# A change to a kernel

A Trainium2 kernel in Tile. Each change is traced through the code before it is run; then its result is given, and at the end why.

## The inputs

From the reference program:

~~~python
kernel_name = 'mk_cond_seq_d1_seqx_r2_b22e02'
~~~

The reference program's inputs, by name, type and shape:

~~~text
x: float32 [2, 2048, 576]
cond_1152: float32 [2, 576]
L0_cond_W_qkv: float32 [576, 1728]
L0_cond_b_qkv: float32 [1728]
L0_cond_W_proj: float32 [576, 576]
L0_cond_b_proj: float32 [576]
L0_cond_W_fc1: float32 [576, 2304]
L0_cond_b_fc1: float32 [2304]
L0_cond_W_fc2: float32 [2304, 576]
L0_cond_b_fc2: float32 [576]
L0_cond_W_ada: float32 [576, 3456]
L0_cond_b_ada: float32 [3456]
~~~

## The kernel

This version passes the check below. Parts that the changes do not touch are left out, as marked.

~~~python
import math
from contextlib import ExitStack
import concourse.bass as bass
import concourse.tile as tile
from concourse import mybir
from concourse.bass import ds, ts
from concourse.masks import make_identity
from concourse._compat import with_exitstack
F32 = mybir.dt.float32
AF = mybir.ActivationFunctionType
ALU = mybir.AluOpType
AX = mybir.AxisListType
PSUM = bass.MemoryType.PSUM
DRAM = bass.MemoryType.DRAM
P = 128
EPS = 1e-06
@with_exitstack
def dit_block_kernel(
    ctx: ExitStack,
    tc: tile.TileContext,
    x: bass.AP,
    cond: bass.AP,
# ... lines 23 to 33 left out
):
    nc = tc.nc
    B, L, C = x.shape
    H = 16
    D = C // H
    FF = w_fc1.shape[1]
    SCALE = D ** (-0.5)
    KC = (C + P - 1) // P
    KL = C - (KC - 1) * P
    CP = KC * P
    QB = 512
    NQB = L // QB
    TB = QB // P
    HA = D + 1
    NF = FF // P
    C2 = C // 2
    HALF = L // 2
    NG = HALF // (2 * P)
    def seq(ins):
        return tc.keep_in_program_order(ins)
    def rows(kc):
        return P if kc < KC - 1 else KL + 1
    def pieces(w):
        return w[0 : (KC - 1) * P].rearrange("(kc p) n -> p kc n", p=P), w[(KC - 1) * P : C]
    const = ctx.enter_context(tc.tile_pool(name="const", bufs=1))
    scratch = ctx.enter_context(tc.tile_pool(name="scratch", bufs=1, space=DRAM))
    qk_d = [scratch.tile([2 * C, L], F32, name=f"qk_d{b}") for b in range(B)]
    v_d = [scratch.tile([L, H * HA], F32, name=f"v_d{b}") for b in range(B)]
    wpr_d = [scratch.tile([C + 1, C], F32, name=f"wpr_d{b}") for b in range(B)]
    w2_d = [scratch.tile([FF, C], F32, name=f"w2_d{b}") for b in range(B)]
    gb_d = [scratch.tile([C], F32, name=f"gb_d{b}") for b in range(B)]
    NB = B * NQB
    o_d = [scratch.tile([C, QB], F32, name=f"o_d{k}") for k in range(NB)]
    sum_d = [scratch.tile([H, QB], F32, name=f"sum_d{k}") for k in range(NB)]
    rec_d = [scratch.tile([H, QB], F32, name=f"rec_d{k}") for k in range(NB)]
    m_d = [scratch.tile([P, TB], F32, name=f"m_d{u}") for u in range(NB * H)]
    ident = const.tile([P, P], F32, name="ident")
    make_identity(nc, ident)
    qscale = const.tile([P, 1], F32, name="qscale")
    nc.vector.memset(qscale, 1.0)
    nc.vector.memset(qscale[0:64, :], SCALE)
    mod = const.tile([P, 4, KC, B], F32, name="mod")
    nc.vector.memset(mod, 0.0)
    nc.vector.memset(mod[KL : KL + 1, :, KC - 1, :], 1.0)
    def stats_of(pool, src, mv, name):
        st = pool.tile([P, 2, nc.vector.BN_STATS_DIM], F32, tag="st", name=f"st_{name}", bufs=4)
        for n in range(2):
            seq(nc.vector.bn_stats(out=st[:, n, :], in_=src[:, ts(n, C2)]))
        seq(nc.vector.bn_aggr(out=mv, in_=st))
    def rstd_of(pool, mvs, name):
        n = mvs.shape[1]
        rs = pool.tile([P, TB], F32, tag="rs", name=f"rs_{name}", bufs=2)
        y = rs[:, :n]
        v = pool.tile([P, TB], F32, tag="va", name=f"va_{name}", bufs=2)[:, :n]
        t = pool.tile([P, TB], F32, tag="te", name=f"te_{name}", bufs=2)[:, :n]
        whole = lambda a: a.bitcast(mybir.dt.int32)
        seq(nc.vector.tensor_scalar_add(v, mvs[:, :, 1], EPS))
        seq(nc.vector.tensor_single_scalar(whole(t), whole(v), 1, op=ALU.arith_shift_right))
# ... lines 92 to 96 left out
        for _ in range(3):
# ... lines 98 to 100 left out
        nm = pool.tile([P, TB], F32, tag="nm", name=f"nm_{name}", bufs=2)
# ... lines 102 to 106 left out
        return rs, nm
    def modulated(dst, pt, norm, kc, b, on_act):
        sc, sh = (mod[:, 2 * norm + i, kc, b : b + 1] for i in range(2))
        if on_act:
            seq(nc.scalar.activation(dst, pt, AF.Identity, bias=sh, scale=sc))
        else:
            seq(nc.vector.tensor_scalar(dst, pt, sc, sh, op0=ALU.mult, op1=ALU.add))
    with ExitStack() as front:
        enter = front.enter_context
        ps_w = enter(tc.tile_pool(name="ps_w", bufs=3, space=PSUM))
        ps_b = enter(tc.tile_pool(name="ps_b", bufs=2, space=PSUM))
        def wide(name):
            return ps_w.tile([P, 2, 512], F32, tag="w", name=name)
        def bank(name):
            return ps_b.tile([P, 512], F32, tag="b", name=name)
        evp = enter(tc.tile_pool(name="ev", bufs=4))
        wq_p = enter(tc.tile_pool(name="wqkv", bufs=1))
        hp = enter(tc.tile_pool(name="h", bufs=2))
        lnp = enter(tc.tile_pool(name="ln", bufs=4))
        ap = enter(tc.tile_pool(name="ada", bufs=1))
        awp = enter(tc.tile_pool(name="ada_w", bufs=2))
        wgp = enter(tc.tile_pool(name="wg", bufs=3))
        c_in = ap.tile([B, CP], F32, name="c_in")
        nc.vector.memset(c_in, 0.0)
        nc.vector.memset(c_in[:, C : C + 1], 1.0)
        c_raw = ap.tile([B, C], F32, name="c_raw")
        seq(nc.sync.dma_start(out=c_raw, in_=cond))
        def load_ada(part):
            cols = ts(part, C)
            wa = awp.tile([P, KC, C], F32, tag="wa", name=f"wa_{part}")
            main, last = pieces(w_ada)
            seq(nc.sync.dma_start(out=wa[:, 0 : KC - 1, :], in_=main[:, :, cols]))
            seq(nc.sync.dma_start(out=wa[0:KL, KC - 1, :], in_=last[:, cols]))
            seq(nc.sync.dma_start(out=wa[KL : KL + 1, KC - 1, :], in_=b_ada[cols].unsqueeze(0)))
            return wa
        def queries_keys_values(b, tb):
            mvs = lnp.tile([P, TB, nc.vector.BN_AGGR_DIM], F32, tag="mv", name=f"mv_{b}_{tb}", bufs=2)
            xts, xns = [], []
            for i in range(TB):
                xt = lnp.tile([P, C], F32, tag="xt", name=f"xt_{b}_{tb}_{i}", bufs=8)
# ... lines 147 to 152 left out
            for i in range(TB):
                xn = lnp.tile([P, CP], F32, tag="xn", name=f"xn_{b}_{tb}_{i}", bufs=6)
# ... lines 155 to 163 left out
            hT = hp.tile([P, KC, QB], F32, tag="hT", name=f"hT_{b}_{tb}")
# ... lines 165 to 170 left out
            for m in range(2 * C // P):
# ... lines 172 to 182 left out
                ev = evp.tile([P, QB], F32, tag="ev", name=f"ev_{b}_{tb}_{m}")
# ... lines 184 to 191 left out
            for i in range(TB):
# ... lines 193 to 205 left out
                vt = evp.tile([P, H, HA], F32, tag="vt", name=f"vt_{b}_{t}", bufs=3)
# ... lines 207 to 219 left out
        w_in = wq_p.tile([P, KC, 3 * C], F32, name="w_in")
        main, last = pieces(w_qkv)
# ... lines 222 to 230 left out
        pt = bank("pt_c")
        for kc in range(KC):
            seq(nc.tensor.transpose(pt[:, ts(kc, B)], c_in[:, ts(kc, P)], ident[:B, :B]))
        cT = ap.tile([P, KC, B], F32, name="cT")
        seq(nc.vector.tensor_copy(cT.rearrange("p k b -> p (k b)"), pt[:, 0 : KC * B]))
        c_bc = ap.tile([P, B, KC, P], F32, name="c_bc")
# ... lines 237 to 268 left out
        def gates(part, made):
            wa = was.pop(part)
            for b in range(B):
# ... lines 272 to 283 left out
                g = ap.tile([P, C], F32, name=f"gate_{part}_{b}")
# ... lines 285 to 291 left out
        def gated(jobs):
            ws = []
            def load(i):
                src, rows_, n = jobs[i][:3]
                w = wgp.tile([P, 3, C], F32, tag="wg_in", name=f"wgi_{i}")
                seq(nc.gpsimd.dma_start(out=w[:rows_, :n, :], in_=src))
                ws.append(w)
# ... lines 299 to 302 left out
            for i, (_, rows_, n, gs, dsts) in enumerate(jobs):
                if i + 2 < len(jobs):
                    load(i + 2)
                for b in range(B):
                    wg = wgp.tile([P, 3, C], F32, tag="wg", name=f"wg_{i}_{b}")
# ... lines 308 to 316 left out
        def later():
# ... lines 318 to 329 left out
            half = [ap.tile([P, C], F32, name=f"half_{b}") for b in range(B)]
            for b in range(B):
                seq(nc.vector.tensor_scalar_mul(half[b], g2[b], 0.5))
                r = ap.tile([1, C], F32, name=f"b2_{b}")
# ... lines 334 to 375 left out
        for _ in rest:
            pass
    NU = NB * H
    with ExitStack() as main_part:
        pool = lambda name, bufs, **kw: main_part.enter_context(
            tc.tile_pool(name=name, bufs=bufs, **kw)
        )
        ps_s = pool("ps_s", 2, space=PSUM)
        ps_f = pool("ps_f", 2, space=PSUM)
# ... lines 385 to 387 left out
        np_ = pool("n", 2)
        bp = pool("blk", 2)
        mp = pool("mlp", 2)
        xp = pool("xn", 4)
        class Unit:
            def __init__(self, u):
                self.u = u
                self.blk, self.h = divmod(u, H)
                self.b, self.qb = divmod(self.blk, NQB)
                self.es = {}
            def load_keys(self):
                u, b, h = self.u, self.b, self.h
                self.kT = kp.tile([P, HALF], F32, tag="kT", name=f"kT_{u}")
                self.qT = kp.tile([P, QB], F32, tag="qT", name=f"qT_{u}")
                for i in range(2):
                    at = ds(64 * i, D)
                    seq(
                        nc.sync.dma_start(
                            out=self.kT[at, :], in_=qk_d[b][ds(C + h * D, D), ts(i, HALF)]
                        )
                    )
                    seq(
                        nc.sync.dma_start(
                            out=self.qT[at, :], in_=qk_d[b][ds(h * D, D), ts(self.qb, QB)]
                        )
                    )
            def load_values(self):
                self.v = kp.tile([P, L // P * HA + 64 - HA], F32, tag="v", name=f"v_{self.u}")
                nt = L // P * HA
                seq(nc.vector.memset(self.v[:, nt:], 0.0))
                seq(
                    nc.sync.dma_start(
                        out=self.v[:, :nt].rearrange("p (t e) -> p t e", e=HA),
                        in_=v_d[self.b].rearrange("(t p) e -> p t e", p=P)[
                            :, :, ds(self.h * HA, HA)
                        ],
                    )
                )
            def scores(self, g):
                e = ep.tile([P, 2, 2, QB], F32, tag="e", name=f"e_{self.u}_{g}")
                self.es[g] = e
                tiles = []
                for j in range(2):
                    s = ps_s.tile([P, 2, 512], F32, tag="s", name=f"s_{self.u}_{g}_{j}")
                    for i in range(2):
                        at = ds(64 * i, D)
                        for c in range(2):
                            seq(
                                nc.tensor.matmul(
                                    s[ts(c, 64), i, :],
                                    lhsT=self.kT[at, ds((2 * g + j) * P + 64 * c, 64)],
                                    rhs=self.qT[at, :],
                                    start=True,
                                    stop=True,
                                )
                            )
                    tiles.append(s)
                return tiles
            def keep(self, g, tiles):
                for j, s in enumerate(tiles):
                    seq(nc.scalar.copy(self.es[g][:, j], s))
            def maxima(self, g):
                e = self.es[g].rearrange("p j i n -> p (j i n)")
                top = lambda out, x, y: seq(nc.vector.tensor_max(out, x, y))
                if g == 0:
                    return
                if g == 1:
                    self.acc = np_.tile([P, 4 * QB], F32, tag="acc", name=f"acc_{self.u}", bufs=1)
                    top(self.acc, self.es[0].rearrange("p j i n -> p (j i n)"), e)
                    return
                a = self.acc
                if g < NG - 1:
                    top(a, a, e)
                    return
                h = 2 * QB
                top(a[:, :h], a[:, :h], a[:, h:])
                top(a[:, :QB], a[:, :QB], a[:, QB:h])
                top(a[:, h:], e[:, :h], e[:, h:])
                top(a[:, h : h + QB], a[:, h : h + QB], a[:, h + QB :])
                self.am = a[:, :QB]
                top(self.am, a[:, :QB], a[:, h : h + QB])
            def turn(self):
                self.pt = bank(f"mt_{self.u}").rearrange("p (i n) -> p i n", i=TB)
                for i in range(TB):
                    seq(
                        nc.tensor.transpose(
                            self.pt[:, i, :],
                            self.am.rearrange("p (n i) -> p i n", i=TB)[:, i, :],
                            ident,
                        )
                    )
            def across(self):
                mx = np_.tile([P, TB], F32, tag="mx", name=f"mx_{self.u}")
                seq(nc.vector.tensor_reduce(out=mx, in_=self.pt, op=ALU.max, axis=AX.X))
                seq(nc.sync.dma_start(out=m_d[self.u], in_=mx))
                self.m = np_.tile([P, QB], F32, tag="m", name=f"m_{self.u}")
                flat = m_d[self.u].rearrange("p i -> (p i)")
                seq(nc.sync.dma_start(out=self.m, in_=flat.partition_broadcast(P)))
            def less(self, g):
                e = self.es[g].rearrange("p j i n -> p (j i) n")
                m = self.m.unsqueeze(1).to_broadcast([P, 4, QB])
                seq(nc.vector.tensor_sub(e, e, m))
            def exps(self, g):
                e = self.es[g].rearrange("p j i n -> p (j i n)")
                seq(nc.scalar.activation(e, e, AF.Exp))
            def weigh(self, g):
                if g == 0:
                    self.av = ps_v.tile([P, 2, 512], F32, tag="av", name=f"av_{self.u}")
                e = self.es.pop(g)
                for j in range(2):
                    for r in range(2):
                        for i in range(2):
                            c = 2 * g + j
                            seq(
                                nc.tensor.matmul(
                                    self.av[ts(i, 64), r, :],
                                    lhsT=self.v[ts(r, 64), ds((c + i * (HALF // P)) * HA, 64)],
                                    rhs=e[ts(r, 64), j, i, :],
                                    start=(c == 0),
                                    stop=(c == HALF // P - 1),
                                )
                            )
            def take(self):
                self.up = np_.tile([P, QB], F32, tag="up", name=f"up_{self.u}", bufs=1)
                seq(nc.scalar.copy(self.up, self.av[:, 0, :]))
                seq(nc.vector.tensor_add(self.up, self.up, self.av[:, 1, :]))
            def store(self):
                o = np_.tile([P, QB], F32, tag="o", name=f"o_{self.u}", bufs=1)
                seq(nc.scalar.copy(o[:HA, :], self.up[64 : 64 + HA, :]))
                seq(nc.vector.tensor_add(o[:HA, :], o[:HA, :], self.up[:HA, :]))
                seq(nc.sync.dma_start(out=o_d[self.blk][ts(self.h, D), :], in_=o[1:HA, :]))
                seq(nc.sync.dma_start(out=sum_d[self.blk][ds(self.h, 1), :], in_=o[0:1, :]))
        NT3 = 3
        state = {"wpr": None, "turn": 0}
        flat_rows = lambda t: t.rearrange("h (a x) -> (h a) x", x=H * QB // P)
        def bank(name):
            return ps_f.tile([P, 512], F32, tag="f", name=name)
        def room(name):
            if not state["busy"]:
                state["turn"] += 1
                if state["turn"] % 3:
                    t = ps_s.tile([P, 2, 512], F32, tag="s", name=name)
                    return [t[:, n, :] for n in range(2)]
            return [bank(f"{name}_{n}") for n in range(2)]
        def load_cols(key, w, bias, lo, n):
            t = mp.tile([P, KC, 2 * P], F32, tag="w1", name=f"w1_{key}_{lo}")
            main, last = pieces(w)
            cols = ds(lo, n)
            seq(nc.gpsimd.dma_start(out=t[:, 0 : KC - 1, :n], in_=main[:, :, cols]))
            seq(nc.gpsimd.dma_start(out=t[0:KL, KC - 1, :n], in_=last[:, cols]))
            seq(
                nc.gpsimd.dma_start(out=t[KL : KL + 1, KC - 1, :n], in_=bias[cols].unsqueeze(0))
            )
            return t
        def load_square(key, src):
            if state["wpr"] is None or state["wpr"][0] != key:
                t = bp.tile([P, KC, C], F32, tag="wpr", name=f"wpr_{key}", bufs=1)
                rest, bias = src
                main = rest[0 : (KC - 1) * P].rearrange("(kc p) n -> p kc n", p=P)
                seq(nc.gpsimd.dma_start(out=t[:, 0 : KC - 1, :], in_=main))
                seq(nc.gpsimd.dma_start(out=t[0:KL, KC - 1, :], in_=rest[(KC - 1) * P : C]))
                seq(nc.gpsimd.dma_start(out=t[KL : KL + 1, KC - 1, :], in_=bias))
                state["wpr"] = (key, t)
            return state["wpr"][1]
        def load_x(key, b, qb):
            xs = []
            for i in range(TB):
                t = bp.tile([P, C], F32, tag="x2", name=f"x2_{key}_{i}", bufs=6)
                seq(nc.gpsimd.dma_start(out=t, in_=x[b, ts(qb * TB + i, P), :]))
                xs.append(t)
            return xs
        def normed(key, xs, mvs):
            xns, by = [], []
            def make(lo, hi):
                if not by:
                    by.extend(rstd_of(bp, mvs, key))
                rs, nm = by
                for i in range(lo, hi):
                    xn = xp.tile([P, CP], F32, tag="xn", name=f"xn_{key}_{i}")
                    seq(nc.vector.memset(xn[:, C:CP], 0.0))
                    seq(
                        nc.scalar.activation(
                            xn[:, 0:C], xs[i], AF.Identity,
                            bias=nm[:, i : i + 1], scale=rs[:, i : i + 1],
                        )
                    )
                    xns.append(xn)
            half = TB // 2
            return xns, [lambda: make(0, half), lambda: make(half, TB)]
        def turned(key, xns, norm, b):
            h2 = bp.tile([P, KC, QB], F32, tag="big", name=f"h_{key}")
            state["h"] = h2
            for kc in range(0, KC, 2):
                n = min(2, KC - kc)
                pt = room(f"pt_{key}_{kc}")
                for j in range(n):
                    for i in range(TB):
                        seq(
                            nc.tensor.transpose(
                                pt[j][:, ts(i, P)], xns[i][:, ts(kc + j, P)], ident
                            )
                        )
                def take(kc=kc, n=n, pt=pt):
                    for j in range(n):
                        modulated(h2[:, kc + j, :], pt[j], norm, kc + j, b, True)
                yield 0.5 * n, take
        made = {}
        def tokens(b, tb):
            key = f"q{b}_{tb}"
            xs = load_x(key, b, tb)
            mvs = bp.tile([P, TB, nc.vector.BN_AGGR_DIM], F32, tag="mv", name=f"mv_{key}")
            yield
            yield
            for i in range(0, TB, 2):
                stats_of(bp, xs[i], mvs[:, i, :], f"{key}_{i}")
                stats_of(bp, xs[i + 1], mvs[:, i + 1, :], f"{key}_{i + 1}")
                yield
            made[key], steps = normed(key, xs, mvs)
            for f in steps:
                f()
                yield
        def projections(b, tb):
            key = f"q{b}_{tb}"
            wv = load_square("v", (w_qkv[:, 2 * C :], b_qkv[2 * C :].unsqueeze(0)))
            pairs = [(m, min(2, 2 * C // P - m)) for m in range(0, 2 * C // P, 2)]
            ws = {m: load_cols(key, w_qkv, b_qkv, m * P, n * P) for m, n in pairs[:2]}
            yield from turned(key, made.pop(key), 0, b)
            hT = state["h"]
            for at, (m, n) in enumerate(pairs):
                w = ws.pop(m)
                ev = mp.tile([P, 2, QB], F32, tag="gT", name=f"ev_{key}_{m}", bufs=5)
                for j in range(n):
                    if j == 0:
                        pq = room(f"pq_{key}_{m}") if not state["busy"] else [bank(f"pq_{key}_{m}")]
                    elif len(pq) == j:
                        pq.append(bank(f"pq_{key}_{m}_{j}"))
                    for kc in range(KC):
                        seq(
                            nc.tensor.matmul(
                                pq[j],
                                lhsT=w[: rows(kc), kc, ts(j, P)],
                                rhs=hT[: rows(kc), kc, :],
                                start=(kc == 0),
                                stop=(kc == KC - 1),
                            )
                        )
                    def take(m=m, n=n, j=j, src=pq[j], ev=ev):
                        by = SCALE if m + j < C // P else qscale if m + j == C // P else 1.0
                        seq(nc.scalar.activation(ev[:, j, :], src, AF.Copy, scale=by))
                        if j == n - 1:
                            to = qk_d[b][ds(m * P, n * P), ts(tb, QB)]
                            seq(
                                nc.gpsimd.dma_start(
                                    out=to.rearrange("(j p) q -> p j q", p=P), in_=ev[:, :n, :]
                                )
                            )
                    if j == n - 1 and at + 2 < len(pairs):
                        m2, n2 = pairs[at + 2]
                        ws[m2] = load_cols(key, w_qkv, b_qkv, m2 * P, n2 * P)
                    yield 4.27, take
            for i in range(TB):
                pv = room(f"pv_{key}_{i}")
                for n in range(2):
                    for kc in range(KC):
# ... lines 652 to 660 left out
                def take(i=i, pv=pv):
                    t = mp.tile([P, 2 * QB], F32, tag="gT", name=f"vt_{key}_{i}", bufs=5)
                    vt = t[:, : H * HA].rearrange("p (n h e) -> p n h e", n=2, h=H // 2)
                    seq(nc.vector.memset(vt[:, :, :, 0:1], 1.0))
                    for n in range(2):
                        src = pv[n][:, :C2].rearrange("p (h d) -> p h d", d=D)
                        seq(nc.scalar.copy(vt[:, n, :, 1:HA], src))
                    seq(
                        nc.gpsimd.dma_start(
                            out=v_d[b][ts(tb * TB + i, P), :], in_=t[:, : H * HA]
                        )
                    )
                if i == TB - 1 and tb == NQB - 1:
                    squares(0)
                yield 4.95, take
        outs = {}
        later = []
        def flush():
            for f in later:
                f()
            later.clear()
        def squares(k):
            b = k // NQB
            return load_square(f"p{b}", (wpr_d[b][0:C], wpr_d[b][C : C + 1]))
        def gather(k):
            sums = bp.tile([P, H * QB // P], F32, tag="sums", name=f"sums_{k}")
            seq(nc.gpsimd.dma_start(out=sums, in_=flat_rows(sum_d[k])))
            oT = bp.tile([P, KC, QB], F32, tag="big", name=f"oT_{k}")
# ... lines 689 to 703 left out
            for kc in range(KC + 2):
                if kc < KC:
                    m = P if kc < KC - 1 else KL
                    r = bp.tile([P, C], F32, tag="r", name=f"r_{k}_{kc}", bufs=3)[:, :QB]
                    f = kc * P
                    while f < kc * P + m:
                        n = min(D - f % D, kc * P + m - f)
                        seq(
# ... lines 712 to 722 left out
        begun = {}
        def load_w1(k, f):
            return load_cols(f"b{k}", w_fc1, b_fc1, f * P, 2 * P)
        def begin(k):
            b, qb = divmod(k, NQB)
            oT = outs.pop(k)
            wpr = squares(k)
            x2s = load_x(f"b{k}", b, qb)
            w1s = {f: load_w1(k, f) for f in (0, 2)}
            gb = bp.tile([P, C], F32, tag="r", name=f"gb_{k}", bufs=3)
            seq(nc.gpsimd.dma_start(out=gb, in_=gb_d[b].partition_broadcast(P)))
            mvs = bp.tile([P, TB, nc.vector.BN_AGGR_DIM], F32, tag="mv", name=f"mv2_{k}")
            xns, steps = normed(f"b{k}", x2s, mvs)
            begun[k] = (x2s, w1s, xns, steps, gb)
            for i in range(TB):
                po = room(f"po_{k}_{i}")
                for n in range(2):
                    for kc in range(KC):
                        seq(
                            nc.tensor.matmul(
                                po[n][:, :C2],
                                lhsT=oT[: rows(kc), kc, ts(i, P)],
                                rhs=wpr[: rows(kc), kc, ts(n, C2)],
                                start=(kc == 0),
                                stop=(kc == KC - 1),
                            )
                        )
                def residual(i=i, po=po):
                    for n in range(2):
                        to = x2s[i][:, ts(n, C2)]
                        seq(nc.vector.tensor_add(to, po[n][:, :C2], to))
                    stats_of(bp, x2s[i], mvs[:, i, :], f"2_{k}_{i}")
                yield 4.95, residual
            if k + 1 < NB and (k + 1) // NQB != b:
                squares(k + 1)
        def block(k):
            b, qb = divmod(k, NQB)
            if k not in begun:
                yield from begin(k)
                for f in begun[k][3]:
                    yield 0.0, f
            x2s, w1s, xns, _, gb = begun.pop(k)
            extra = [
                lambda i=i: seq(nc.vector.tensor_add(x2s[i], x2s[i], gb)) for i in range(TB)
            ]
            w2m = w2_d[b].rearrange("(f p) n -> p f n", p=P)
            w2s = {}
            def load_w2(f):
                t = mp.tile([P, 2, C], F32, tag="w2", name=f"w2_{k}_{f}", bufs=NF // NT3 // 2)
                seq(nc.gpsimd.dma_start(out=t, in_=w2m[:, f : f + 2, :]))
                w2s[f] = t
            for f in range(0, NF // NT3, 2):
                load_w2(f)
            yield from turned(f"b{k}", xns, 1, b)
            h2 = state["h"]
            per = NF // NT3
            gTs = {}
            def up_to(f):
                w1 = w1s.pop(f)
                gT = mp.tile([P, 2, QB], F32, tag="gT", name=f"gT_{k}_{f}", bufs=5)
                gTs[f] = gT
                pf = [] if state["busy"] else room(f"pf_{k}_{f}")
                for j in range(2):
                    if len(pf) == j:
                        pf.append(bank(f"pf_{k}_{f}_{j}"))
                    for kc in range(KC):
                        seq(
                            nc.tensor.matmul(
                                pf[j],
                                lhsT=w1[: rows(kc), kc, ts(j, P)],
                                rhs=h2[: rows(kc), kc, :],
                                start=(kc == 0),
                                stop=(kc == KC - 1),
                            )
                        )
                    def first(j=j, src=pf[j]):
                        seq(nc.scalar.copy(gT[:, j, :], src))
                        if j == 0:
                            if extra:
                                extra.pop(0)()
                            return
                        t = mp.tile([P, 2, QB], F32, tag="th", name=f"th_{k}_{f}", bufs=1)
                        seq(nc.scalar.activation(t, gT, AF.Square, scale=0.044715**0.5))
                        seq(
                            nc.vector.scalar_tensor_tensor(
                                t, t, 1.0, gT, op0=ALU.add, op1=ALU.mult
                            )
                        )
                        def second():
                            seq(nc.scalar.activation(t, t, AF.Tanh, scale=(2.0 / math.pi) ** 0.5))
                            seq(
                                nc.vector.scalar_tensor_tensor(
                                    gT, t, 1.0, gT, op0=ALU.add, op1=ALU.mult
                                )
                            )
                        later.append(second)
                    if j == 1 and f + 4 < NF:
                        w1s[f + 4] = load_w1(k, f + 4)
                    yield 4.27, first
            def down(part):
                f0 = part * per
                for i in range(TB):
                    py = room(f"py_{k}_{part}_{i}")
                    for n in range(2):
                        for j in range(per):
                            f = f0 + j
                            seq(
                                nc.tensor.matmul(
                                    py[n][:, :C2],
                                    lhsT=gTs[f - f % 2][:, f % 2, ts(i, P)],
                                    rhs=w2s[f - f % 2][:, f % 2, ts(n, C2)],
                                    start=(j == 0),
                                    stop=(j == per - 1),
                                )
                            )
                    def add(i=i, py=py):
                        for n in range(2):
                            to = x2s[i][:, ts(n, C2)]
                            seq(nc.vector.tensor_add(to, py[n][:, :C2], to))
                        if part == NT3 - 1:
                            seq(
                                nc.gpsimd.dma_start(
                                    out=out[b, ts(qb * TB + i, P), :], in_=x2s[i]
                                )
                            )
                    if i == TB - 1:
                        for f in range(f0 + per, min(NF, f0 + 2 * per), 2):
                            load_w2(f)
                    yield 5.94, add
            for f in range(0, NF, 2):
                yield from up_to(f)
                if f and f % per == 0:
                    yield from down(f // per - 1)
            flush()
            last = down(NT3 - 1)
            yield next(last)
            yield next(last)
            steps = []
            if len(work) > 1 and work[1][2] == k + 1 and work[1][0] is None:
                yield from begin(k + 1)
                steps = list(begun[k + 1][3])
            for cost, add in last:
                def both(add=add, f=steps.pop(0) if steps else None):
                    add()
                    if f is not None:
                        f()
                yield cost, both
        units = [Unit(u) for u in range(NU)]
        AHEAD = NG + 3
        RATE = 2.66
        work = [[tokens(1, tb), projections(1, tb), None] for tb in range(NQB)]
        credit = 12.0
        state["busy"] = True
        units[0].load_keys()
        while work[0][0] is not None:
            if next(work[0][0], 0) == 0:
                work[0][0] = None
        def advance():
            for item in work[:2]:
                if item[0] is not None:
                    if next(item[0], 0) == 0:
                        item[0] = None
                    return
        def fill(floor):
            nonlocal credit
            credit = min(credit + RATE, 20.0)
            advance()
            while work and credit > floor:
                if work[0][0] is not None:
                    break
                step = next(work[0][1], None)
                if step is None:
                    work.pop(0)
                    continue
                credit -= step[0]
                return step
            return 0.0, None
        turning = None
        for G in range(-AHEAD, NU * NG + 1):
# ... lines 902 to 908 left out
            if tiles:
                units[su].keep(sg, tiles)
            cost, done = fill(-8.0 if G < 0 or g % 2 == 0 else RATE)
            lu, lg = divmod(G + 1, NG)
            if 0 <= G + 1 < NU * NG:
                units[lu].less(lg)
                units[lu].exps(lg)
            if tiles:
                units[su].maxima(sg)
                if sg == NG - 1:
                    turning = units[su]
            flush()
            if done is not None:
                done()
            if 0 <= G < NU * NG:
                units[u].weigh(g)
            if turning is not None and sg != NG - 1:
                turning.turn()
                turning.across()
                turning = None
            if 0 <= G < NU * NG and g == NG - 1:
                units[u].take()
                def store(done=units[u]):
                    done.store()
                    if done.h == H - 1:
                        k = done.blk
                        work.append([gather(k), block(k), k])
                later.append(store)
        state["busy"] = False
        while work:
# ... lines 939 to 942 left out
            _, done = fill(0.0)
            if done is not None:
                done()
_INS = [
    "x",
# ... lines 948 to 959 left out
_OUTS = [((2, 2048, 576), "float32")]
def kernel(**inputs):
# ... lines 962 to 968 left out
    for name in _INS:
        a = _np.ascontiguousarray(inputs[name])
        arrays[f"in_{name}_dram"] = a
        args.append(
            nc.dram_tensor(
# ... lines 974 to 976 left out
    for i, (shape, dtype) in enumerate(_OUTS):
        dt = _mybir.dt.from_np(_np.dtype(dtype))
        args.append(nc.dram_tensor(f"out_{i}_dram", shape, dt, kind="ExternalOutput").ap())
# ... lines 980 to 985 left out
~~~

## The check

Each version is built for the chip and then run in the instruction-level simulator with its race detector on. The run must end, and the outputs must be finite and agree with the reference within bounds. A version can fail by a data race, a semaphore race, a deadlock, NaN or inf, wrong values, a read of memory that it has not written, or a refusal by the build. The simulator fills memory that was never written with NaN and refuses most reads of bytes that still belong to an earlier tile. Tile gives a tile its slot at its first write; tiles of one tag take their slots in the order in which the code first writes them, while other ready work may be reordered; a deadlock over slots is found when the kernel is built.

## Change 1, to the kernel above

~~~diff
--- before.py
+++ after.py
@@ -447,25 +447,18 @@
                 for j, s in enumerate(tiles):
                     seq(nc.scalar.copy(self.es[g][:, j], s))
             def maxima(self, g):
-                e = self.es[g].rearrange("p j i n -> p (j i n)")
+                one, two = (self.es[g][:, j].rearrange("p i n -> p (i n)") for j in range(2))
                 top = lambda out, x, y: seq(nc.vector.tensor_max(out, x, y))
                 if g == 0:
-                    return
-                if g == 1:
-                    self.acc = np_.tile([P, 4 * QB], F32, tag="acc", name=f"acc_{self.u}", bufs=1)
-                    top(self.acc, self.es[0].rearrange("p j i n -> p (j i n)"), e)
+                    self.acc = np_.tile([P, 2 * QB], F32, tag="acc", name=f"acc_{self.u}", bufs=1)
+                    top(self.acc, one, two)
                     return
                 a = self.acc
-                if g < NG - 1:
-                    top(a, a, e)
-                    return
-                h = 2 * QB
-                top(a[:, :h], a[:, :h], a[:, h:])
-                top(a[:, :QB], a[:, :QB], a[:, QB:h])
-                top(a[:, h:], e[:, :h], e[:, h:])
-                top(a[:, h : h + QB], a[:, h : h + QB], a[:, h + QB :])
-                self.am = a[:, :QB]
-                top(self.am, a[:, :QB], a[:, h : h + QB])
+                top(a, a, one)
+                top(a, a, two)
+                if g == NG - 1:
+                    self.am = a[:, :QB]
+                    top(self.am, a[:, :QB], a[:, QB:])
             def turn(self):
                 self.pt = bank(f"mt_{self.u}").rearrange("p (i n) -> p i n", i=TB)
                 for i in range(TB):
@@ -522,13 +515,13 @@
         flat_rows = lambda t: t.rearrange("h (a x) -> (h a) x", x=H * QB // P)
         def bank(name):
             return ps_f.tile([P, 512], F32, tag="f", name=name)
-        def room(name):
+        def room(name, n=2):
             if not state["busy"]:
                 state["turn"] += 1
                 if state["turn"] % 3:
                     t = ps_s.tile([P, 2, 512], F32, tag="s", name=name)
-                    return [t[:, n, :] for n in range(2)]
-            return [bank(f"{name}_{n}") for n in range(2)]
+                    return [t[:, i, :] for i in range(2)]
+            return [bank(f"{name}_{i}") for i in range(n)]
         def load_cols(key, w, bias, lo, n):
             t = mp.tile([P, KC, 2 * P], F32, tag="w1", name=f"w1_{key}_{lo}")
             main, last = pieces(w)
@@ -552,7 +545,7 @@
         def load_x(key, b, qb):
             xs = []
             for i in range(TB):
-                t = bp.tile([P, C], F32, tag="x2", name=f"x2_{key}_{i}", bufs=6)
+                t = bp.tile([P, C], F32, tag="x2", name=f"x2_{key}_{i}", bufs=8)
                 seq(nc.gpsimd.dma_start(out=t, in_=x[b, ts(qb * TB + i, P), :]))
                 xs.append(t)
             return xs
@@ -576,21 +569,18 @@
             return xns, [lambda: make(0, half), lambda: make(half, TB)]
         def turned(key, xns, norm, b):
             h2 = bp.tile([P, KC, QB], F32, tag="big", name=f"h_{key}")
-            state["h"] = h2
-            for kc in range(0, KC, 2):
-                n = min(2, KC - kc)
-                pt = room(f"pt_{key}_{kc}")
-                for j in range(n):
-                    for i in range(TB):
-                        seq(
-                            nc.tensor.transpose(
-                                pt[j][:, ts(i, P)], xns[i][:, ts(kc + j, P)], ident
-                            )
-                        )
-                def take(kc=kc, n=n, pt=pt):
-                    for j in range(n):
-                        modulated(h2[:, kc + j, :], pt[j], norm, kc + j, b, True)
-                yield 0.5 * n, take
+            def piece(kc):
+                pt = room(f"pt_{key}_{kc}", 1)[0]
+                for i in range(TB):
+                    seq(nc.tensor.transpose(pt[:, ts(i, P)], xns[i][:, ts(kc, P)], ident))
+                return 0.5, lambda: modulated(h2[:, kc, :], pt, norm, kc, b, True)
+            return h2, [lambda kc=kc: piece(kc) for kc in range(KC)]
+        lights = []
+        ready = {}
+        def lit():
+            while lights:
+                cost, take = lights.pop(0)()
+                yield cost if lights else 1.0, take
         made = {}
         def tokens(b, tb):
             key = f"q{b}_{tb}"
@@ -611,41 +601,15 @@
             wv = load_square("v", (w_qkv[:, 2 * C :], b_qkv[2 * C :].unsqueeze(0)))
             pairs = [(m, min(2, 2 * C // P - m)) for m in range(0, 2 * C // P, 2)]
             ws = {m: load_cols(key, w_qkv, b_qkv, m * P, n * P) for m, n in pairs[:2]}
-            yield from turned(key, made.pop(key), 0, b)
-            hT = state["h"]
-            for at, (m, n) in enumerate(pairs):
-                w = ws.pop(m)
-                ev = mp.tile([P, 2, QB], F32, tag="gT", name=f"ev_{key}_{m}", bufs=5)
-                for j in range(n):
-                    if j == 0:
-                        pq = room(f"pq_{key}_{m}") if not state["busy"] else [bank(f"pq_{key}_{m}")]
-                    elif len(pq) == j:
-                        pq.append(bank(f"pq_{key}_{m}_{j}"))
-                    for kc in range(KC):
-                        seq(
-                            nc.tensor.matmul(
-                                pq[j],
-                                lhsT=w[: rows(kc), kc, ts(j, P)],
-                                rhs=hT[: rows(kc), kc, :],
-                                start=(kc == 0),
-                                stop=(kc == KC - 1),
-                            )
-                        )
-                    def take(m=m, n=n, j=j, src=pq[j], ev=ev):
-                        by = SCALE if m + j < C // P else qscale if m + j == C // P else 1.0
-                        seq(nc.scalar.activation(ev[:, j, :], src, AF.Copy, scale=by))
-                        if j == n - 1:
-                            to = qk_d[b][ds(m * P, n * P), ts(tb, QB)]
-                            seq(
-                                nc.gpsimd.dma_start(
-                                    out=to.rearrange("(j p) q -> p j q", p=P), in_=ev[:, :n, :]
-                                )
-                            )
-                    if j == n - 1 and at + 2 < len(pairs):
-                        m2, n2 = pairs[at + 2]
-                        ws[m2] = load_cols(key, w_qkv, b_qkv, m2 * P, n2 * P)
-                    yield 4.27, take
-            for i in range(TB):
+            if key not in ready:
+                ready[key] = turned(key, made.pop(key), 0, b)
+                lights.extend(ready[key][1])
+            last = tb == NQB - 1
+            yield from lit()
+            hT = ready.pop(key)[0]
+            def next_ready():
+                return len(work) > 1 and work[1][0] is None
+            def values(i):
                 pv = room(f"pv_{key}_{i}")
                 for n in range(2):
                     for kc in range(KC):
@@ -658,7 +622,7 @@
                                 stop=(kc == KC - 1),
                             )
                         )
-                def take(i=i, pv=pv):
+                def take():
                     t = mp.tile([P, 2 * QB], F32, tag="gT", name=f"vt_{key}_{i}", bufs=5)
                     vt = t[:, : H * HA].rearrange("p (n h e) -> p n h e", n=2, h=H // 2)
                     seq(nc.vector.memset(vt[:, :, :, 0:1], 1.0))
@@ -670,9 +634,56 @@
                             out=v_d[b][ts(tb * TB + i, P), :], in_=t[:, : H * HA]
                         )
                     )
-                if i == TB - 1 and tb == NQB - 1:
-                    squares(0)
-                yield 4.95, take
+                return 4.95, take
+            if last:
+                for i in range(TB):
+                    step = values(i)
+                    if i == TB - 1:
+                        squares(0)
+                    yield step
+            steps = []
+            for at, (m, n) in enumerate(pairs):
+                w = ws.pop(m)
+                ev = mp.tile([P, 2, QB], F32, tag="gT", name=f"ev_{key}_{m}", bufs=5)
+                for j in range(n):
+                    pq = room(f"pq_{key}_{m}_{j}", 1)[0]
+                    for kc in range(KC):
+                        seq(
+                            nc.tensor.matmul(
+                                pq,
+                                lhsT=w[: rows(kc), kc, ts(j, P)],
+                                rhs=hT[: rows(kc), kc, :],
+                                start=(kc == 0),
+                                stop=(kc == KC - 1),
+                            )
+                        )
+                    def take(m=m, n=n, j=j, src=pq, ev=ev, f=steps.pop(0) if steps else None):
+                        by = SCALE if m + j < C // P else qscale if m + j == C // P else 1.0
+                        seq(nc.scalar.activation(ev[:, j, :], src, AF.Copy, scale=by))
+                        if j == n - 1:
+                            to = qk_d[b][ds(m * P, n * P), ts(tb, QB)]
+                            seq(
+                                nc.gpsimd.dma_start(
+                                    out=to.rearrange("(j p) q -> p j q", p=P), in_=ev[:, :n, :]
+                                )
+                            )
+                        if f is not None:
+                            f()
+                    if j == n - 1 and at + 2 < len(pairs):
+                        m2, n2 = pairs[at + 2]
+                        ws[m2] = load_cols(key, w_qkv, b_qkv, m2 * P, n2 * P)
+                    yield 4.27, take
+                if last and at + 3 == len(pairs) and next_ready():
+                    yield from begin(0)
+                    steps = list(begun[0][1])
+            if last:
+                return
+            for i in range(TB):
+                yield values(i)
+                if i == 0 and next_ready():
+                    to = f"q{b}_{tb + 1}"
+                    ready[to] = turned(to, made.pop(to), 0, b)
+                    lights.extend(ready[to][1])
         outs = {}
         later = []
         def flush():
@@ -704,7 +715,7 @@
             for kc in range(KC + 2):
                 if kc < KC:
                     m = P if kc < KC - 1 else KL
-                    r = bp.tile([P, C], F32, tag="r", name=f"r_{k}_{kc}", bufs=3)[:, :QB]
+                    r = bp.tile([P, QB], F32, tag="r", name=f"r_{k}_{kc}", bufs=3)
                     f = kc * P
                     while f < kc * P + m:
                         n = min(D - f % D, kc * P + m - f)
@@ -728,12 +739,9 @@
             oT = outs.pop(k)
             wpr = squares(k)
             x2s = load_x(f"b{k}", b, qb)
-            w1s = {f: load_w1(k, f) for f in (0, 2)}
-            gb = bp.tile([P, C], F32, tag="r", name=f"gb_{k}", bufs=3)
-            seq(nc.gpsimd.dma_start(out=gb, in_=gb_d[b].partition_broadcast(P)))
             mvs = bp.tile([P, TB, nc.vector.BN_AGGR_DIM], F32, tag="mv", name=f"mv2_{k}")
             xns, steps = normed(f"b{k}", x2s, mvs)
-            begun[k] = (x2s, w1s, xns, steps, gb)
+            begun[k] = (x2s, steps, xns)
             for i in range(TB):
                 po = room(f"po_{k}_{i}")
                 for n in range(2):
@@ -759,12 +767,10 @@
             b, qb = divmod(k, NQB)
             if k not in begun:
                 yield from begin(k)
-                for f in begun[k][3]:
+                for f in begun[k][1]:
                     yield 0.0, f
-            x2s, w1s, xns, _, gb = begun.pop(k)
-            extra = [
-                lambda i=i: seq(nc.vector.tensor_add(x2s[i], x2s[i], gb)) for i in range(TB)
-            ]
+            x2s, _, xns = begun.pop(k)
+            w1s = {f: load_w1(k, f) for f in (0, 2)}
             w2m = w2_d[b].rearrange("(f p) n -> p f n", p=P)
             w2s = {}
             def load_w2(f):
@@ -773,32 +779,38 @@
                 w2s[f] = t
             for f in range(0, NF // NT3, 2):
                 load_w2(f)
-            yield from turned(f"b{k}", xns, 1, b)
-            h2 = state["h"]
+            if k not in ready:
+                ready[k] = turned(f"b{k}", xns, 1, b)
+                lights.extend(ready[k][1])
+            yield from lit()
+            h2 = ready.pop(k)[0]
+            gb = xp.tile([P, CP], F32, tag="xn", name=f"gb_{k}")[:, :C]
+            seq(nc.gpsimd.dma_start(out=gb, in_=gb_d[b].partition_broadcast(P)))
+            extra = [
+                lambda i=i: seq(nc.vector.tensor_add(x2s[i], x2s[i], gb)) for i in range(TB)
+            ]
             per = NF // NT3
             gTs = {}
             def up_to(f):
                 w1 = w1s.pop(f)
                 gT = mp.tile([P, 2, QB], F32, tag="gT", name=f"gT_{k}_{f}", bufs=5)
                 gTs[f] = gT
-                pf = [] if state["busy"] else room(f"pf_{k}_{f}")
                 for j in range(2):
-                    if len(pf) == j:
-                        pf.append(bank(f"pf_{k}_{f}_{j}"))
+                    pf = room(f"pf_{k}_{f}_{j}", 1)[0]
                     for kc in range(KC):
                         seq(
                             nc.tensor.matmul(
-                                pf[j],
+                                pf,
                                 lhsT=w1[: rows(kc), kc, ts(j, P)],
                                 rhs=h2[: rows(kc), kc, :],
                                 start=(kc == 0),
                                 stop=(kc == KC - 1),
                             )
                         )
-                    def first(j=j, src=pf[j]):
+                    def first(j=j, src=pf):
                         seq(nc.scalar.copy(gT[:, j, :], src))
                         if j == 0:
-                            if extra:
+                            if f and extra:
                                 extra.pop(0)()
                             return
                         t = mp.tile([P, 2, QB], F32, tag="th", name=f"th_{k}_{f}", bufs=1)
@@ -853,25 +865,26 @@
                 yield from up_to(f)
                 if f and f % per == 0:
                     yield from down(f // per - 1)
-            flush()
-            last = down(NT3 - 1)
-            yield next(last)
-            yield next(last)
             steps = []
             if len(work) > 1 and work[1][2] == k + 1 and work[1][0] is None:
                 yield from begin(k + 1)
-                steps = list(begun[k + 1][3])
-            for cost, add in last:
+                steps = list(begun[k + 1][1])
+            flush()
+            ahead = bool(steps)
+            for i, (cost, add) in enumerate(down(NT3 - 1)):
                 def both(add=add, f=steps.pop(0) if steps else None):
                     add()
                     if f is not None:
                         f()
                 yield cost, both
+                if i == 1 and ahead:
+                    ready[k + 1] = turned(f"b{k + 1}", begun[k + 1][2], 1, (k + 1) // NQB)
+                    lights.extend(ready[k + 1][1])
         units = [Unit(u) for u in range(NU)]
         AHEAD = NG + 3
         RATE = 2.66
         work = [[tokens(1, tb), projections(1, tb), None] for tb in range(NQB)]
-        credit = 12.0
+        credit = -50.0
         state["busy"] = True
         units[0].load_keys()
         while work[0][0] is not None:
@@ -887,7 +900,8 @@
             nonlocal credit
             credit = min(credit + RATE, 20.0)
             advance()
-            while work and credit > floor:
+            cost, dones = 0.0, []
+            while work and credit > floor and len(dones) < 2 and cost < 1.0:
                 if work[0][0] is not None:
                     break
                 step = next(work[0][1], None)
@@ -895,9 +909,9 @@
                     work.pop(0)
                     continue
                 credit -= step[0]
-                return step
-            return 0.0, None
-        turning = None
+                cost += step[0]
+                dones.append(step[1])
+            return cost, dones
         for G in range(-AHEAD, NU * NG + 1):
             u, g = divmod(G, NG)
             su, sg = divmod(G + AHEAD, NG)
@@ -908,24 +922,31 @@
             tiles = units[su].scores(sg) if su < NU else None
             if tiles:
                 units[su].keep(sg, tiles)
-            cost, done = fill(-8.0 if G < 0 or g % 2 == 0 else RATE)
+            cu, cg = divmod(G - 1 + AHEAD, NG)
+            chain = cg == NG - 1 and 0 <= cu < NU
+            cost, dones = fill(99.0 if chain else -99.0 if G < 0 or g % 2 == 0 else RATE)
+            if g % 2 and not dones:
+                for _ in range(1 if chain else 2):
+                    if lights:
+                        cost, done = lights.pop(0)()
+                        credit -= cost
+                        dones.append(done)
             lu, lg = divmod(G + 1, NG)
+            if tiles and lg == 0:
+                units[su].maxima(sg)
             if 0 <= G + 1 < NU * NG:
                 units[lu].less(lg)
                 units[lu].exps(lg)
-            if tiles:
-                units[su].maxima(sg)
-                if sg == NG - 1:
-                    turning = units[su]
-            flush()
-            if done is not None:
-                done()
             if 0 <= G < NU * NG:
                 units[u].weigh(g)
-            if turning is not None and sg != NG - 1:
-                turning.turn()
-                turning.across()
-                turning = None
+            if chain:
+                units[cu].turn()
+                units[cu].across()
+            if tiles and lg != 0:
+                units[su].maxima(sg)
+            flush()
+            for done in dones:
+                done()
             if 0 <= G < NU * NG and g == NG - 1:
                 units[u].take()
                 def store(done=units[u]):
@@ -940,8 +961,10 @@
             flush()
             while work[0][0] is not None:
                 advance()
-            _, done = fill(0.0)
-            if done is not None:
+            _, dones = fill(0.0)
+            if lights and not dones[0:1]:
+                dones.append(lights.pop(0)()[1])
+            for done in dones:
                 done()
 _INS = [
     "x",
~~~

### Trace

1. The hunks in order.
- `maxima`: "acc" shrinks from `[P, 4 * QB]` to `[P, 2 * QB]`, and both j halves are folded at every g.
- `room`: gains a count n.
- `load_x`: tag "x2" goes from 6 to 8 bufs.
- `turned`: returns h2 ("big") and a list of pieces; `lights`, `ready` and `lit` are new.
- `projections`: the last tb runs values first, then pairs, with `begin(0)` inside; other tbs prepare the next turn.
- `gather`: r becomes `[P, QB]`.
- `begin`/`block`: the w1 loads move into `block`; gb moves from tag "r" to tag "xn"; extras start at f=2.
- Tail of `block`: `begin(k + 1)` comes before the last `down`, and lights are queued after i == 1.
- `fill`: up to two steps per call; credit starts at -50.
- Main loop: `chain` replaces `turning`, and maxima, weigh and turn are reordered.

Gather, projections and the main loop are partly left out. FF = 4C = 2304 is assumed, giving NF=18. From C=576 and L=2048: KC=5, KL=64, TB=4, NQB=4, NG=4, AHEAD=7.

2. Does `maxima` still cover all scores? `one` and `two` are `[128, 1024]` views of es[g][:, 0] and es[g][:, 1], contiguous in (i n). g=0 writes acc = max(one, two); g=1..3 fold both; g=3 folds the two i halves into `a[:, :QB]`. All 16 pieces (4 g, 2 j, 2 i) are included, and every read lies inside 2*QB. Each `tensor_max` has SBUF inputs starting at partition 0. Closed.

3. Is "acc", with one buffer, overwritten before `turn` reads it? Unit u has sg=0 at G=4u-7 and sg=3 at G=4u-4. `chain` needs (G+6)%4 == 3, so its turn is at G=4u-3. The next unit's g=0 is also at G=4(u+1)-7=4u-3. In that trip lg=(G+1)%4=2, so maxima runs under `if tiles and lg != 0`, after `units[cu].turn()`. The new acc write therefore follows every old reader. The early maxima occurs only at G≡3, where sg=2. At G=-7, cu=-1 and `0 <= cu` excludes it. The last unit's chain falls at G=4*127-3, inside the range. Closed.

4. Is `m` ready before `less`? Unit u's first less is at G=4u-1, two trips after across at 4u-3. "m" has two buffers: m_u is read through G=4u+2 and m_{u+1} is written at 4u+1, so at most two are live. Closed.

5. Can the two "f" banks be oversubscribed? While busy, a light or a pq/pf takes one, and a pv/po/py takes two but costs at least 4.95, so `cost < 1.0` ends the fill. Two lights take two. At a chain trip floor=99 exceeds the cap of 20, so fill takes no step; at most one light is popped (one bank) and `mt` takes the other. `across` reads mt immediately, and the light's take runs in that trip's dones. Every bank therefore has its reader emitted before the next trip. With `busy` false, `room` uses "s" or "f", and scores no longer use "s". Closed.

6. Can a matmul read h2 before the last take is emitted? `lit` yields `cost if lights else 1.0`, so the last piece makes cost at least 1 and stops fill; its take runs in the same trip. A light popped by the main loop is appended to that trip's dones. `ready.pop(key)[0]` is reached only after `lights` is empty, at the earliest in the next fill. Each piece binds kc by `lambda kc=kc` and has its own pt. Closed.

7. "big" has two buffers. During non-last projections hT_tb and hT_{tb+1} are live; gather is not yet in `work[:2]`. During tb=3, hT_3 and oT_0 are live. Block k has h2_k and oT_{k+1}; after `begin(k + 1)` has emitted its po matmuls and all up_to matmuls have been emitted, h2_{k+1} can take a slot. gather(k+2) starts only after block k leaves `work`. If oT_{k+1} precedes h2_k, begin(k) has still released oT_k first. No new tile waits on a later emission.

8. "xn" has four buffers and now also holds gb. gb is written after `yield from lit()`, when all four xn tiles of block k have had their transposes emitted. Its readers are the four extras at f=2,4,6,8. The next four xn tiles come from `both` in the final `down`, after f=16. For tokens(tb+2), `make` comes on the fifth advance after becoming work[1]; the five lights of tb+1 begin by the fill that opens that projection. Starting at g=0: 2, then 1 at chain, then 2. Starting at g=3: 2, 2, 1. All transposes are emitted within three or four trips, before the fifth. Closed.

9. "x2" with eight buffers: four of block k plus four of k+1; block k-1's out DMAs were emitted earlier. "w1" with two: the loads moved to block start, after the previous block's up_to. "wpr" with one: in tb=3, `squares(0)` follows `values(3)`, the last reader of wv. "gT" with five: at most f=6..12 are live at once, four tiles. Space: x2 +4608, acc -4096, r -768 bytes, net -256 per partition. Closed.

10. Do the generators produce things before use? In tb=3 there are 5 pairs (the last has n=1), so at=2 triggers `begin(0)`; at=3 has j=0 and 1, which take both normed steps. The residuals run first, so mvs is complete at `rstd_of`. In block k, `ahead` holds after begin; down i=0 and 1 run both steps; after i == 1 resumes, `begun[k + 1][2]` holds four xns. In the non-begun path the two 0.0 steps fill one call and run in order. Extras add gb after xn has read x2; addition with the `down` sums commutes.

11. Does moving `flush()` leave a gT unfinished? The last `second` is appended in the dones of f=16. Without begin, the next resume runs `flush()` before `down`; with begin, several loop flushes pass. Closed.

12. Does credit -50 delay batch 1's projections past unit 64? Even g has floor -99, so each unit gets two forced steps. The four tbs need 16, 13, 14 and 14 fills plus four for begin, six of them at G<0: finished near unit 27. qk_d[1] and v_d[1] are thus written in program order well before their loads. In the tail, credit is set to 8.0 each trip, so fill resumes; pending lights always belong to a block still in `work`.

13. Weighing: no read precedes its write, and each slot wait points to earlier code. The riskiest new access is gb in tag "xn", closed by `yield from lit()` before it; next is acc reuse, closed by `turn` preceding maxima at lg != 0. The residual doubt is in the left-out loop lines. The forecast is a pass.

Verdict before the run: it passes the check (chance of passing: 87 in 100).

### Result

The version passed the check.

## Why change 1 passed

A near version deadlocked:

~~~text
DeadlockException: Deadlock detected!
Tile pv_q1_3_0_1_4395 (needed by I-4401, InstMatmult from kernel.py::615) is waiting for a slot of tag 'f' of pool 'ps_f' (bufs=2); all of that tag's slots are held by pt_q1_3_4_0_4389, pv_q1_3_0_0_4394.
If the tiles on a line above must be live at the same time, raise bufs= for their tag or give some of them another tag.
  line 1002, in kernel: with _tile.TileContext(nc) as tc:
~~~

From that version to this one:

~~~diff
--- before.py
+++ after.py
@@ -580,5 +580,6 @@
         def lit():
             while lights:
-                yield lights.pop(0)()
+                cost, take = lights.pop(0)()
+                yield cost if lights else 1.0, take
         made = {}
         def tokens(b, tb):
@@ -604,4 +605,5 @@
                 ready[key] = turned(key, made.pop(key), 0, b)
                 lights.extend(ready[key][1])
+            last = tb == NQB - 1
             yield from lit()
             hT = ready.pop(key)[0]
@@ -634,5 +636,4 @@
                     )
                 return 4.95, take
-            last = tb == NQB - 1
             if last:
                 for i in range(TB):
@@ -884,5 +885,5 @@
         RATE = 2.66
         work = [[tokens(1, tb), projections(1, tb), None] for tb in range(NQB)]
-        credit = 12.0
+        credit = -50.0
         state["busy"] = True
         units[0].load_keys()
@@ -924,5 +925,5 @@
             cu, cg = divmod(G - 1 + AHEAD, NG)
             chain = cg == NG - 1 and 0 <= cu < NU
-            cost, dones = fill(-8.0 if G < 0 or g % 2 == 0 else RATE)
+            cost, dones = fill(99.0 if chain else -99.0 if G < 0 or g % 2 == 0 else RATE)
             if g % 2 and not dones:
                 for _ in range(1 if chain else 2):
~~~

The place most easily broken is the fifth piece of `turned`, the last light of a projection. Its `pt` takes one slot of tag 'f', and the `take` that reads it is emitted only after `fill` returns.

`fill` goes on while `len(dones) < 2 and cost < 1.0`. In the near version `lit` yielded that piece at 0.5. If it is the first step of a call, `fill` resumes the generator, `lit` ends, and at tb=3 (`last`) `values(0)` runs at once. `room` asks for two banks while busy: with `pt_q1_3_4_0` that makes three, against two slots. The message names exactly these: `pt_q1_3_4_0_4389` and `pv_q1_3_0_0_4394` hold the slots, and `pv_q1_3_0_1_4395` waits. The matmul waits for a reader written after it, and that reader, which writes `hT[:, 4, :]`, waits for the `values(0)` matmuls that read `hT[:, 4, :]`, one of them behind the waiting matmul in program order.

Here `yield cost if lights else 1.0, take` charges 1.0 for the last piece, so `fill` stops and the `take` in `dones` comes before any `values` call. A light popped by the main loop also has its `take` run in the same trip. At other tb the near version's next step is a `pq` with one bank, so that pair fits two slots. The new floors and `credit` do not stop the failing pair, since an even g still lets `fill` run at -99.0; the 99.0 at a chain trip keeps `fill` from taking banks beside `mt`.

The message reports the slots as held; that a slot is freed only after all of its tile's uses is how Tile releases tiles. The build refused the near program, so nothing reaches a chip.

The trace in hindsight. Steps 5 and 6 together decide it. Step 6 quotes the deciding line and says it makes cost at least 1 and stops `fill`, but asks about reads of h2. Step 5 counts the banks, yet does not combine one 0.5 light with a two-bank `values` step, the pair in the near message; step 13 ranks gb and acc as riskier.

Recounted: chain at G=4u-3, five pairs with `begin(0)` at at=2, and 4608 - 4096 - 768 = -256 bytes agree.

Steps on `gather`, the loop's key and value loads, and NF=18 rested on left-out lines or an assumption. The pass settles those doubts for the simulator; the chip is not run.

To carry over. When a scheduler begins to take several generator steps before emitting their readers, add up the PSUM slots of every pair of steps it can take in one call, above all where a cheap step is the last before a two-bank one.
